# A change to a kernel

A Trainium2 kernel in raw Bass. Each change is traced through the code before it is run; then its result is given, and at the end why.

## The inputs

From the reference program:

~~~python
kernel_name = 'mk_vit_tower_d2_tok_img1024_r4_1f72a9'
~~~

The reference program's inputs, by name, type and shape:

~~~text
x: float32 [64, 3, 168, 168]
L0_tok_pixel_masks: float32 [4, 1, 168, 168]
L0_tok_conv_w: float32 [256, 3, 14, 14]
L0_tok_class_emb: float32 [256]
L0_tok_la_ln_q_g: float32 [256]
L0_tok_la_ln_q_b: float32 [256]
L0_tok_la_wq: float32 [256, 256]
L0_tok_la_ln_kv_g: float32 [256]
L0_tok_la_ln_kv_b: float32 [256]
L0_tok_la_wkv: float32 [256, 512]
L0_tok_la_proj_w: float32 [256, 256]
L0_tok_la_proj_b: float32 [256]
L0_tok_ga_ln_q_g: float32 [256]
L0_tok_ga_ln_q_b: float32 [256]
L0_tok_ga_wq: float32 [256, 256]
L0_tok_ga_ln_kv_g: float32 [256]
L0_tok_ga_ln_kv_b: float32 [256]
L0_tok_ga_wkv: float32 [256, 512]
L0_tok_ga_proj_w: float32 [256, 256]
L0_tok_ga_proj_b: float32 [256]
L0_tok_mod_w: float32 [256, 256]
L0_tok_mod_b: float32 [256]
L0_attn_W_Iq: float32 [128, 256]
L0_attn_W_Ik: float32 [128, 256]
L0_attn_W_Iw: float32 [4, 256]
L0_attn_gate_bias: float32 [4]
L0_attn_head_importance_bias: float32 [16]
L0_attn_W_q: float32 [256, 256]
L0_attn_W_k: float32 [256, 256]
L0_attn_W_v: float32 [256, 256]
L0_attn_W_gv: float32 [256, 256]
L0_attn_W_go: float32 [256, 256]
L0_attn_W_o: float32 [256, 256]
L0_ffn_g1: float32 [256]
L0_ffn_g2: float32 [256]
L0_ffn_Wq: float32 [256, 256]
L0_ffn_Wkc: float32 [64, 256]
L0_ffn_Wvc: float32 [64, 256]
L0_ffn_Wo: float32 [256, 256]
L0_ffn_Wr: float32 [8, 256]
L0_ffn_expert_bias: float32 [8]
L0_ffn_sW1: float32 [256, 256]
L0_ffn_sW2: float32 [256, 256]
L0_ffn_sW3: float32 [256, 256]
L0_ffn_eW1: float32 [8, 256, 256]
L0_ffn_eW2: float32 [8, 256, 256]
L0_ffn_eW3: float32 [8, 256, 256]
L1_attn_W_Q: float32 [8, 256, 32]
L1_attn_W_K: float32 [8, 256, 32]
L1_attn_W_V: float32 [8, 256, 32]
L1_attn_W_G: float32 [256, 256]
L1_attn_W_O: float32 [256, 256]
L1_attn_gn_weight: float32 [256]
L1_attn_gn_bias: float32 [256]
L1_ffn_W1: float32 [1024, 256]
L1_ffn_b1: float32 [1024]
L1_ffn_W2: float32 [256, 1024]
L1_ffn_b2: float32 [256]
~~~

## The kernel

This version passes the check below. Parts that the changes do not touch are left out, as marked.

~~~python
from contextlib import ExitStack
import numpy as np
import concourse.bass as bass
from concourse import mybir
F32 = mybir.dt.float32
ALU = mybir.AluOpType
ACT = mybir.ActivationFunctionType
AX = mybir.AxisListType
P = 128
B = 64
HB = B // 2
T = 17
HW = 16
C = 256
PATCH_K = 588
K_REST = PATCH_K - 4 * P
NJ = 9
ITERS = 8
XC = NJ * P
# ... lines 20 to 27 left out
QC = C // 4
FIXED = T * 256 + T * T * 4 + NJ * C + 2 * T * 16
# ... lines 30 to 39 left out
       ("b1", 8), ("b2", 2)]
VCOL = {}
_n = 0
for _name, _k in VEC:
# ... lines 44 to 50 stand in the diff
    with ctx:
        def sb(name, shape):
            return ctx.enter_context(nc.sbuf_tensor(name, shape, F32))
        sems = {}
        def sem(name):
            if name not in sems:
                sems[name] = ctx.enter_context(nc.semaphore(name))
            return sems[name]
# ... lines 59 to 89 left out
        prodW = take(NJ * C)
        prods = [prodW[:, 0:T * QC], prodW[:, T * QC:2 * T * QC]]
# ... lines 92 to 99 left out
        kv_flat = take(NJ * 2 * KVS)
        kv_raw = kv_flat.rearrange("p (j s n) -> p j s n", j=NJ, s=2)
# ... lines 102 to 113 left out
        sc = take(NJ * 8)
        sm8 = take(8)
        qb8 = take(8)
        st10 = take(10)
# ... lines 118 to 120 left out
        exp_flat = take(9 * 3 * 512)
        w_exp = exp_flat.rearrange("p (e w k n) -> p e w k n", e=9, w=3, k=2)
# ... lines 123 to 126 left out
        w_mqa_flat, w_mo_flat, w_r_flat = take(2 * (C + P + QC)), take(512), take(16)
        w_mqa, w_mo = w2(w_mqa_flat), w2(w_mo_flat)
        w_mq, w_mk, w_mv = w_mqa[:, :, 0:C], w_mqa[:, :, C:C + P], w_mqa[:, :, C + P:C + P + QC]
# ... lines 130 to 135 left out
        w_f1 = exp_flat[:, 0:2048].rearrange("p (k n) -> p k n", k=2)
        w_f2 = exp_flat[:, 2048:4096].rearrange("p (k n) -> p k n", k=8)
        tern = exp_flat[:, 4096:8192]
        w_t1 = tern[:, 0:2048].rearrange("p (k n) -> p k n", k=2)
        w_t2 = tern[:, 2048:4096].rearrange("p (k n) -> p k n", k=8)
        gam = small[:, 400:410]
        hid = qkv_of[0][:, 0:16 * CH].rearrange("p (u k n) -> p u k n", u=2, k=8)
        class Mqa:
            def __init__(self, s):
                at_ = [0]
                def part(n):
                    at_[0] += n
                    return qkv_of[s][:, at_[0] - n:at_[0]]
                self.q = part(2 * NH).rearrange("p (m n) -> p m n", m=2)
                self.k = part(NH)
                self.v_flat = part(8 * QC)
# ... lines 152 to 160 left out
        Y4 = [6, 7, 0, 1]
# ... lines 162 to 168 left out
        NORM_BANKS = {"lnga": X4, "ln0": X4, "ln1": Y4, "rms1": Y4, "rms2": Y4, "ln2": X4, "ln3": X4}
# ... lines 170 to 177 left out
        def _(sp):
# ... lines 179 to 211 left out
            for e in range(9):
                load(w_exp[:, e], a["experts"][:, e], "w_exp_in")
# ... lines 214 to 230 left out
        def _(pe):
# ... lines 232 to 264 left out
            def window_kv(i, drained=()):
                pe.wait_ge(sem("conv_evac"), 6 * i + 6)
                waits(drained)
                for j in range(NJ):
# ... lines 269 to 278 left out
                for j in range(NJ):
# ... lines 280 to 331 left out
            def to_channels(name, s, src, nt, banks, ready, drained=()):
                waits(drained)
                pe.wait_ge(sem(ready), s + 1)
                for g in range((nt + 7) // 8):
                    for t in range(8 * g, min(8 * g + 8, nt)):
                        for r in range(2):
                            last = mm(ps[64 * r:64 * r + 64, banks[g], (t % 8) * QC:(t % 8 + 1) * QC]
                                      .rearrange("p (m b) -> p m b", m=2),
                                      src[:, t, 0:QC], spread[:, r], start=True, stop=True, skip_group_check=True)
# ... lines 341 to 351 left out
            def global_kv(s):
                if s == 0:
# ... lines 354 to 359 left out
                    for q in range(4):
                        for k in range(2):
                            last = mm(ps[32 * q:32 * q + 32, 3, 0:QC], small[:, 16 + 64 * k:16 + 64 * k + 32],
# ... lines 363 to 367 left out
            def class_output(s):
                to_channels("gagg", s, small[:, 272:336].unsqueeze(1), 1, X4, "gatt_done", [("gkv_used", 8 * s + 8)])
# ... lines 370 to 383 left out
            def att0_channels(s):
                to_channels("att0", s, qkv(s, 256), T, Y4, "att0_done", [("win_done", ITERS), ("moe_used", 4 * s)])
            def att0_output(s):
                linear("wo", s, w_o, oT, CH, Y4, lambda c: [("att0_gated", 2 * s + c + 1)], [("att0_used", 3 * s + 3)])
                norm_stats("ln1", s, hT, CH, lambda c: [("wo_used", 4 * s + 2 * c + 2)], [("wo_used", 4 * s + 4)])
            def mqa_scores(s):
                t_ = mqa_of[s]
                linear("mq", s, w_mq, yT, CH, Y4, lambda c: [norm("rms1", s, "out", c + 1)],
                       [norm("ln1", s, "out", 2), ("w_ffn_in", 48)])
                pe.wait_ge(sem("mq_used"), 4 * s + 3)
                for c in range(2):
                    for k in range(2):
                        last = mm(ps[:, Y4[c], 0:CH], w_mk[:, k, :], yT[:, k, cols(s, c)],
                                  start=(k == 0), stop=(k == 1))
                    last.then_inc(sem("mk_ready"), 1)
                for g in range(8):
                    for k in range(2):
                        for j in range(4):
                            last = mm(ps[32 * j:32 * j + T, Y4[2], g * QC:(g + 1) * QC],
# ... lines 403 to 406 left out
                for i in range(HB):
                    for h in range(4):
                        r = 64 * (h % 2)
                        last = mm(ps[32 * h:32 * h + T, Y4[i // 16], (i % 16) * T:(i % 16 + 1) * T],
# ... lines 411 to 414 left out
            def mqa_weigh(s):
# ... lines 416 to 419 left out
                for g in range(8):
                    last = nc.tensor.transpose(ps[:, Y4[2 + g // 4], (g % 4) * P:(g % 4 + 1) * P],
# ... lines 422 to 425 left out
                for g in range(8):
                    for j in range(4):
                        w_ = t_.pT[32 * j:32 * j + T, g, :].rearrange("p (m r t) -> p r m t", m=2, r=2)
                        for r in range(2):
                            last = mm(ps[64 * r:64 * r + 64, Y4[j], 2 * T * g:2 * T * (g + 1)]
# ... lines 431 to 435 left out
            def att1_output(s):
                linear("mo", s, w_mo, oT, CH, Y4, lambda c: [("att1_used", 4 * s + 4)])
                norm_stats("rms2", s, xT, CH, lambda c: [("mo_used", 4 * s + 2 * c + 2)], [("mo_used", 4 * s + 4)])
            def router(s):
                after(pe, *norm("rms2", s, "out", 2))
                for t in range(5):
                    n = min(P, NH - t * P)
                    for k in range(2):
                        c0 = s * NH + t * P
                        last = mm(ps[0:n, Y4[0], t * NEXP:(t + 1) * NEXP], yT[:, k, c0:c0 + n], w_r[:, k, :],
                                  start=(k == 0), stop=(k == 1))
                last.then_inc(sem("logits_ready"), 1)
            def combine(s):
                pe.wait_ge(sem("combine_done"), s + 1)
                cw = small[:, 0:40].rearrange("p (t e) -> p t e", t=5)
                for t in range(5):
                    n = min(P, NH - t * P)
                    last = nc.tensor.transpose(ps[0:NEXP, Y4[1 + t // 4], (t % 4) * P:(t % 4) * P + n],
# ... lines 454 to 459 left out
            def experts(s, c, drained=()):
                base = 36 * s + 18 * c
                waits(drained)
                after(pe, "moe_used", 4 * s + 2 * c)
                for n in range(18 + 2):
                    if n < 18:
                        e, m = n // 2, n % 2
                        if n >= 2:
                            pe.wait_ge(sem("eh_ready"), base + n - 1)
                        for w in range(2):
                            for k in range(2):
                                last = mm(ps[:, 2 + 2 * (n % 2) + w, 0:CH], w_exp[:, e, w, k, m * P:(m + 1) * P],
                                          yT[:, k, cols(s, c)], start=(k == 0), stop=(k == 1))
                            if w == 0 and m == 0 and e < NEXP:
                                mm(ps[:, 6 + e % 2, 0:CH], sel[:, e * P:(e + 1) * P],
                                   cmbT[:, c * CH:(c + 1) * CH], start=True, stop=True)
                        last.then_inc(sem("eup_ready"), 1)
                    if n >= 2:
                        d = n - 2
                        e, k = d // 2, d % 2
                        pe.wait_ge(sem("eh_ready"), base + d + 1)
                        for m in range(2):
                            last = mm(ps[:, m, 0:CH], w_exp[:, e, 2, k, m * P:(m + 1) * P], eh[d % 3],
                                      start=(d == 0), stop=(d == 17))
                        last.then_inc(sem("edown"), 1)
# ... lines 485 to 488 left out
                          [("w_l1_in", 128), norm("ln2", s, "out", 2)])
            def retention_gate(s):
                linear("g", s, w_l1g, xT, CH, X4, lambda c: [], [("qkv2_used", 9 * s + 9)])
# ... lines 492 to 498 stand in the diff
                       [("att2_used", 3 * s + 3), ("gam_used", 1)])
            def mlp(s):
                pe.wait_ge(sem("tern_done"), 1)
# ... lines 502 to 504 left out
                for c in range(2):
                    k0 = 2 * s + c
                    for f in range(8):
                        after(pe, "hid_done", 8 * k0 + f - 3)
                        for k in range(2):
                            last = mm(ps[:, Y4[f % 4], 0:CH], w_t1[:, k, f * P:(f + 1) * P],
# ... lines 511 to 547 left out
            experts(0, 0)
            experts(0, 1)
# ... lines 550 to 554 left out
            retention_gate(0)
            mqa_weigh(1)
            att1_output(1)
            router(1)
# ... lines 559 to 568 stand in the diff
            att2_output(1)
            mlp(1)
        @block.scalar
        def _(act):
# ... lines 573 to 576 left out
            def window_rstd(i):
                act.wait_ge(sem("var10"), i + 1)
                A(st10, st10, ACT.Ln).then_inc(sem("ln10"), 1)
                act.wait_ge(sem("ln10"), i + 1)
                A(st10, st10, ACT.Exp, scale=-0.5).then_inc(sem("rstd10"), 1)
# ... lines 582 to 584 left out
            def conv_evac(i):
                for g in range(2 * NCG):
                    c, m = g // 2, g % 2
                    pc = slice(c * CONV_N, (c + 1) * CONV_N)
                    act.wait_ge(sem("conv_ready"), 6 * i + g + 1)
                    if g == 0:
                        after(act, "sums_ready", i)
                    A(patch_emb[:, m, pc], ps[:, g % 2, 0:CONV_N], ACT.Copy)
# ... lines 593 to 599 stand in the diff
                for j in range(NJ):
                    act.wait_ge(sem("kv_ready"), 9 * i + j + 1)
                    b = 2 + 2 * (j % 2)
# ... lines 603 to 623 left out
            def images_evac(name, s, dst, n, nt, banks, gate=False):
                for g in range((nt + 1) // 2):
# ... lines 626 to 629 left out
                    if gate:
                        A(to[:, :, 0:3 * QC], src[:, :, 0:3 * QC], ACT.Copy)
                        last = A(to[:, :, 3 * QC:4 * QC], src[:, :, 3 * QC:4 * QC], ACT.Sigmoid)
# ... lines 633 to 635 left out
            def channels_evac(name, s, banks):
                for g in range(3):
                    n = min(8, T - 8 * g)
                    act.wait_ge(sem(name + "_ready"), 3 * s + g + 1)
                    c0 = s * NH + 8 * g * HB
                    A(oT[:, :, c0:c0 + n * HB].rearrange("p m (t b) -> p m t b", t=n),
                      ps[:, banks[g], 0:n * QC].rearrange("p (t m b) -> p m t b", t=n, m=2),
                      ACT.Copy).then_inc(sem(name + "_used"), 1)
# ... lines 644 to 675 left out
            def class_output(s):
                act.wait_ge(sem("gagg_ready"), s + 1)
                A(oT[:, :, s * NH:s * NH + HB], ps[:, 2, 0:QC].rearrange("p (m b) -> p m b", m=2),
# ... lines 679 to 688 left out
            def att_exp(name, s, nh, scale):
                act.wait_ge(sem(name + "_max"), s + 1)
                A(S[:, 0:T * T * nh], S[:, 0:T * T * nh], ACT.Exp, scale=scale).then_inc(sem(name + "_exp"), 1)
            def att0_channels(s):
                channels_evac("att0", s, Y4)
# ... lines 694 to 696 left out
            def mqa_scores(s):
                t_ = mqa_of[s]
                for c in range(2):
                    for m in range(2):
                        act.wait_ge(sem("mq_ready"), 4 * s + 2 * c + m + 1)
                        A(t_.q[:, m, c * CH:(c + 1) * CH], ps[:, Y4[2 * c + m], 0:CH],
                          ACT.Copy).then_inc(sem("mq_used"), 1)
                for c in range(2):
                    act.wait_ge(sem("mk_ready"), 2 * s + c + 1)
                    A(t_.k[:, c * CH:(c + 1) * CH], ps[:, Y4[c], 0:CH], ACT.Copy).then_inc(sem("mk_used"), 1)
                act.wait_ge(sem("mv_ready"), s + 1)
                A(t_.v_flat, ps[:, Y4[2], :], ACT.Copy).then_inc(sem("mv_used"), 1)
            def mqa_exp(s):
                t_ = mqa_of[s]
                act.wait_ge(sem("att1_max"), s + 1)
                A(t_.p3[:, :, 0:T], t_.p3[:, :, 0:T], ACT.Exp, scale=QC ** -0.5).then_inc(sem("att1_exp"), 1)
            def mqa_weigh(s):
                t_ = mqa_of[s]
                for b in range(2):
                    act.wait_ge(sem("mpT_ready"), 2 * s + b + 1)
                    A(t_.pT[:, 4 * b:4 * b + 4, :], ps[:, Y4[2 + b], :].rearrange("p (g n) -> p g n", g=4),
                      ACT.Copy).then_inc(sem("mpT_used"), 1)
                for b in range(4):
                    act.wait_ge(sem("att1_ready"), 4 * s + b + 1)
                    to = oT[:, :, s * NH:(s + 1) * NH].rearrange("p m (t g j) -> p m t g j", g=8, j=4)
                    A(to[:, :, :, :, b],
                      ps[:, Y4[b], 0:8 * 2 * T].rearrange("p (b m t) -> p m t b", b=8, m=2),
# ... lines 724 to 729 left out
                act.wait_ge(sem("rw_max"), s + 1)
                A(small[:, 40:80], small[:, 40:80], ACT.Exp).then_inc(sem("rw_exp"), 1)
            def combine(s):
# ... lines 733 to 746 stand in the diff
                images_evac("qkv2", s, qkv(s, 192), 192, T, X4)
            def retention_gate(s):
                for c in range(2):
# ... lines 750 to 752 left out
            def group_norm(s):
                act.wait_ge(sem("gn_var"), s + 1)
                A(S[:, 0:34], S[:, 0:34], ACT.Ln).then_inc(sem("gn_ln"), 1)
                act.wait_ge(sem("gn_ln"), s + 1)
                A(S[:, 0:34], S[:, 0:34], ACT.Exp, scale=-0.5).then_inc(sem("gn_rstd"), 1)
            def mlp(s):
                norm_act("ln3", s, hT, CH, lambda c: [("l1o_used", 4 * s + 2 * c + 2)])
                for c in range(2):
                    k0 = 2 * s + c
                    for f in range(8):
# ... lines 763 to 765 left out
                        A(hid[:, c, f, :], ps[:, Y4[f % 4], 0:CH], ACT.Relu,
# ... lines 767 to 789 left out
            att_exp("att0", 0, 4, 16 ** -0.5)
# ... lines 791 to 804 left out
            att1_output(0)
            att0_qkv(1)
            ln_exp_table()
# ... lines 808 to 814 stand in the diff
            retention_stats(0)
            att0_output(1)
            retention_qkv(0)
            mqa_scores(1)
            mqa_exp(1)
            mqa_weigh(1)
            att1_output(1)
            router(1)
# ... lines 823 to 833 stand in the diff
            mlp(0)
            group_norm(1)
            channels_evac("att2", 1, Y4)
            mlp(1)
        @block.vector
        def _(dve):
# ... lines 840 to 852 left out
            V.memset(ps[:, Y4[2], :], 0.0)
# ... lines 854 to 878 left out
            sc3 = sc.rearrange("p (j h) -> p j h", j=NJ)
            def window_sums(i):
# ... lines 881 to 883 left out
                link(V.tensor_reduce(red_sq, patch_emb.rearrange("p m (j n) -> p m n j", j=NJ), AX.X, ALU.add))
                link(V.tensor_scalar(red, red_sq, 1.0 / NJ, None, ALU.mult))
                V.tensor_copy(yT[:, :, s * NH + r * P:s * NH + (r + 1) * P], red)
# ... lines 887 to 893 stand in the diff
                V.tensor_copy(mean10[:, 0:NJ], kv_raw[:, :, 0, C])
                link(V.tensor_copy(mean10[:, NJ:NJ + 1], st[:, C:C + 1]))
                link(V.tensor_tensor(mean10, mean10, mean10, ALU.mult))
                link(V.tensor_tensor(st10, st[:, 300:310], mean10, ALU.subtract))
                V.tensor_scalar(st10, st10, 0.0, EPS_LN, ALU.max, ALU.add).then_inc(sem("var10"), 1)
                dve.wait_ge(sem("rstd10"), i + 1)
                link(V.scalar_tensor_tensor(out=q_win, in0=st[:, 0:C], scalar=st10[:, NJ:NJ + 1],
                                            in1=bias_row[:, 2 * C:3 * C], op0=ALU.mult, op1=ALU.add))
                prod3 = prodW.rearrange("p (j n) -> p j n", j=NJ)
                V.tensor_tensor(qk_tmp, q_win, bias_row[:, 0:C], ALU.mult)
                link(V.tensor_tensor(prod3, kv_raw[:, :, 0, 0:C],
                                     q_win.unsqueeze(1).to_broadcast([P, NJ, C]), ALU.mult))
                V.tensor_reduce(qb8, qk_tmp.rearrange("p (h d) -> p h d", h=8), AX.X, ALU.add)
                link(V.tensor_reduce(sc, prodW.rearrange("p (a d) -> p a d", d=32), AX.X, ALU.add))
                r9 = st10[:, 0:NJ].unsqueeze(2).to_broadcast([P, NJ, 8])
                link(V.tensor_tensor(sc3, sc3, r9, ALU.mult))
                link(V.tensor_tensor(sc3, sc3, qb8.unsqueeze(1).to_broadcast([P, NJ, 8]), ALU.add))
# ... lines 911 to 916 stand in the diff
                link(V.tensor_tensor(sc3, sc3, qb8.unsqueeze(1).to_broadcast([P, NJ, 8]), ALU.mult))
                link(V.tensor_tensor(sc3, sc3, r9, ALU.mult))
                link(V.tensor_tensor(prodW.rearrange("p (j h d) -> p j h d", j=NJ, h=8),
                                     kv_raw[:, :, 1, 0:C].rearrange("p j (h d) -> p j h d", h=8),
                                     sc3.unsqueeze(3).to_broadcast([P, NJ, 8, 32]), ALU.mult))
                link(V.tensor_reduce(qk_tmp, prodW.rearrange("p (j n) -> p n j", j=NJ), AX.X, ALU.add))
                V.tensor_tensor(aggW[:, i % 4, :], qk_tmp, bias_row[:, C:2 * C], ALU.add).then_inc(sem("win_done"), 1)
                dve.wait_ge(sem("win_done"), i + 1)
            def norm_dve(name, s, src, dst, n, eps, gain=None, drained=()):
# ... lines 926 to 929 left out
                for c in range(2):
# ... lines 931 to 939 left out
                    elif centred:
# ... lines 941 to 945 left out
                        x.append(mark(V.tensor_tensor(
                            dst[:, :, cc], src[:, :, cc],
                            ps[:, banks[2 * c], 0:n].unsqueeze(1).to_broadcast([P, 2, n]), ALU.subtract)))
# ... lines 949 to 952 left out
                for c in range(2):
# ... lines 954 to 956 left out
                    if centred:
                        need(x[c])
                        last = V.tensor_tensor(dst[:, :, cc], dst[:, :, cc],
                                               r.unsqueeze(1).to_broadcast([P, 2, n]), ALU.mult)
# ... lines 961 to 965 left out
            gq = small[:, 144:144 + QC]
            def class_query():
# ... lines 968 to 989 left out
                V.tensor_copy(gq, ps[:, 3, 0:QC]).then_inc(sem("gq_used"), 1)
# ... lines 991 to 1000 left out
            def global_attention(s):
                gkv = qkv(s, 128)[:, 0:HW, :]
                dve.wait_ge(sem("gkv_used"), 8 * s + 8)
                pa = prods[0][:, 0:HW * QC]
# ... lines 1005 to 1007 left out
                link(V.tensor_tensor(pa.rearrange("p (t n) -> p t n", t=HW), gkv[:, :, 0:QC],
                                     gq.unsqueeze(1).to_broadcast([P, HW, QC]), ALU.mult))
                link(V.tensor_reduce(gs, pa.rearrange("p (a d) -> p a d", d=32), AX.X, ALU.add))
                link(V.tensor_reduce(g2, gs.rearrange("p (t h) -> p h t", t=HW), AX.X, ALU.max))
                V.tensor_tensor(gs3, gs3, g2.unsqueeze(1).to_broadcast([P, HW, 2]),
                                ALU.subtract).then_inc(sem("gsc_max"), 1)
                dve.wait_ge(sem("gsc_exp"), s + 1)
                link(V.tensor_reduce(g2, gs.rearrange("p (t h) -> p h t", t=HW), AX.X, ALU.add))
                link(V.reciprocal(gi, g2))
                link(V.tensor_tensor(gs3, gs3, gi.unsqueeze(1).to_broadcast([P, HW, 2]), ALU.mult))
                link(V.tensor_tensor(pa.rearrange("p (t h d) -> p t h d", t=HW, h=2),
                                     gkv[:, :, QC:2 * QC].rearrange("p t (h d) -> p t h d", h=2),
                                     gs3.unsqueeze(3).to_broadcast([P, HW, 2, 32]), ALU.mult))
                V.tensor_reduce(small[:, 272:336], pa.rearrange("p (t n) -> p n t", t=HW), AX.X,
# ... lines 1022 to 1027 left out
            def rotate(x, nh, d, cs, sn):
                xv = x.rearrange("p t (h d) -> p t h d", h=nh)
                pv = prods[0].rearrange("p (t h d) -> p t h d", t=T, h=nh)
                h_ = d // 2
                half = [P, T, nh, h_]
                V.tensor_tensor(pv[:, :, :, 0:h_], xv[:, :, :, h_:d],
                                sn[:, :, 0:h_].unsqueeze(2).to_broadcast(half), ALU.mult)
                link(V.tensor_tensor(pv[:, :, :, h_:d], xv[:, :, :, 0:h_],
# ... lines 1036 to 1043 stand in the diff
                            if t >= 2:
                                need(s_done[t - 2])
                            p_done.append(mark(product(first + t)))
                        if t >= 1:
                            need(p_done[t - 1])
                            s_done.append(mark(reduce(first + t - 1)))
# ... lines 1050 to 1056 stand in the diff
                        prods[t % 2][:, 0:sizes[t] * QC].rearrange("p (k c) -> p k c", c=QC), k_[:, 0:sizes[t], :],
# ... lines 1058 to 1065 stand in the diff
                        prods[t % 2][:, 0:sizes[t] * QC].rearrange("p (k h d) -> p k h d", h=nh, d=d),
                        v_[:, 0:sizes[t], :].rearrange("p k (h d) -> p k h d", h=nh),
                        S[:, t * T * nh:t * T * nh + sizes[t] * nh].rearrange("p (k h) -> p k h", h=nh)
# ... lines 1069 to 1075 stand in the diff
                link(V.tensor_reduce(mx, S[:, 0:T * T * nh].rearrange("p (t k h) -> p t h k", t=T, k=T),
                                     AX.X, ALU.max))
                V.tensor_tensor(s4, s4, mx.unsqueeze(2).to_broadcast([P, T, T, nh]),
                                ALU.subtract).then_inc(sem(name + "_max"), 1)
            def softmax_scale(name, s, nh):
                s4 = S[:, 0:T * T * nh].rearrange("p (t k h) -> p t k h", t=T, k=T)
                ri = prods[0][:, T * nh:2 * T * nh]
                dve.wait_ge(sem(name + "_exp"), s + 1)
                link(V.tensor_reduce(prods[0][:, 0:T * nh].rearrange("p (t h) -> p t h", t=T),
                                     S[:, 0:T * T * nh].rearrange("p (t k h) -> p t h k", t=T, k=T), AX.X, ALU.add))
                link(V.reciprocal(ri, prods[0][:, 0:T * nh]))
                link(V.tensor_tensor(s4, s4, ri.rearrange("p (t h) -> p t h", t=T).unsqueeze(2)
                                     .to_broadcast([P, T, T, nh]), ALU.mult))
            def att0_scores(s):
                q = qkv(s, 256)
                link(V.memset(S, MASKED))
                dve.wait_ge(sem("tab_in"), 64)
                dve.wait_ge(sem("qkv0_used"), 9 * s + 9)
                link(V.tensor_tensor(q[:, :, 128:192], q[:, :, 128:192], q[:, :, 192:256], ALU.mult))
                rotate(q[:, :, 0:64], 4, 16, rope[:, 0], rope[:, 1])
# ... lines 1096 to 1105 stand in the diff
                for b in range(2):
                    dve.wait_ge(sem("msc_ready"), 2 * s + b + 1)
                    half = slice(16 * b, 16 * b + 16)
                    sc_ = ps[:, Y4[b], 0:16 * T].rearrange("p (i k) -> p i k", k=T)
                    link(V.tensor_reduce(t_.top[:, half], sc_, AX.X, ALU.max))
                    last = V.tensor_tensor(t_.p3[:, half, 0:T], sc_,
                                           t_.top[:, half].unsqueeze(2).to_broadcast([P, 16, T]), ALU.subtract)
                last.then_inc(sem("att1_max"), 1)
                dve.wait_ge(sem("att1_exp"), s + 1)
                link(V.tensor_reduce(t_.top, t_.p3[:, :, 0:T], AX.X, ALU.add))
                link(V.reciprocal(t_.inv, t_.top))
                V.tensor_tensor(t_.p3[:, :, 0:T], t_.p3[:, :, 0:T], t_.inv.unsqueeze(2).to_broadcast([P, HB, T]),
                                ALU.mult).then_inc(sem("msc_done"), 1)
            def att2_scores(s):
                q = qkv(s, 192)
                dve.wait_ge(sem("w_l1_in"), 128)
                dve.wait_ge(sem("qkv2_used"), 9 * s + 9)
                rotate(q[:, :, 0:64], 2, 32, xpos[:, 0], xpos[:, 1])
                yield
                rotate(q[:, :, 64:128], 2, 32, xpos[:, 2], xpos[:, 3])
                yield
                yield from scores(q[:, :, 0:64], q[:, :, 64:128], 2, CAUSAL)
                for t in range(T):
                    w = slice(t * T * 2, t * T * 2 + (t + 1) * 2)
                    last = V.tensor_tensor(S[:, w], S[:, w], decay[:, w], ALU.mult)
                link(last)
            def att2_weigh(s):
                q = qkv(s, 192)
                yield from weigh(q[:, :, 128:192], q[:, :, 0:64], 2, CAUSAL)
            def done(name):
                V.memset(prods[0][:, 0:1], 0.0).then_inc(sem(name + "_done"), 1)
            def run(steps_, n=None):
                for i, _ in enumerate(steps_):
                    if n is not None and i + 1 >= n:
                        return
# ... lines 1141 to 1146 left out
            def add_to_h(name, s, banks):
                for c in range(2):
                    for m in range(2):
                        y = hT[:, m, cols(s, c)]
                        dve.wait_ge(sem(name + "_ready"), 4 * s + 2 * c + m + 1)
                        V.tensor_tensor(y, y, ps[:, banks[2 * c + m], 0:CH], ALU.add).then_inc(sem(name + "_used"), 1)
            def att0_output(s):
                add_to_h("wo", s, Y4)
# ... lines 1155 to 1159 left out
            def att1_output(s):
                for c in range(2):
                    for m in range(2):
                        pb = ps[:, Y4[2 * c + m], 0:CH]
# ... lines 1164 to 1168 left out
            def router(s):
# ... lines 1170 to 1173 left out
                cmpA = prods[0][:, 0:320].rearrange("p (t e j) -> p t e j", t=5, e=8)
                cmpB = prods[0][:, 320:640].rearrange("p (t e j) -> p t e j", t=5, e=8)
                rank = prods[0][:, 640:680].rearrange("p (t e) -> p t e", t=5)
# ... lines 1177 to 1179 left out
                V.tensor_copy(small[0:32, 0:40], ps[0:32, Y4[0], 0:40])
                V.tensor_copy(small[32:64, 0:32], ps[32:64, Y4[0], 0:32])
                link(V.tensor_copy(small[64:128, 0:32], ps[64:128, Y4[0], 0:32]))
                link(V.tensor_tensor(rw3, rw3, ebias[:, :].unsqueeze(1).to_broadcast(s58), ALU.add))
                link(V.tensor_reduce(top, rw3, AX.X, ALU.max))
                V.tensor_tensor(rw3, rw3, top.unsqueeze(2).to_broadcast(s58), ALU.subtract).then_inc(sem("lg_max"), 1)
                dve.wait_ge(sem("lg_exp"), s + 1)
                link(V.tensor_reduce(top, rw3, AX.X, ALU.add))
                link(V.reciprocal(inv, top))
                link(V.tensor_tensor(rw3, rw3, inv.unsqueeze(2).to_broadcast(s58), ALU.mult))
                V.tensor_tensor(cmpA, rw3.unsqueeze(2).to_broadcast(s588), rw3.unsqueeze(3).to_broadcast(s588),
                                ALU.is_gt)
                link(V.tensor_tensor(cmpB, rw3.unsqueeze(2).to_broadcast(s588), rw3.unsqueeze(3).to_broadcast(s588),
                                     ALU.is_equal))
                low = lower[:, :].rearrange("p (e j) -> p e j", e=8).unsqueeze(1).to_broadcast(s588)
                link(V.tensor_tensor(cmpB, cmpB, low, ALU.mult))
                link(V.tensor_tensor(cmpA, cmpA, cmpB, ALU.add))
                link(V.tensor_reduce(rank, cmpA, AX.X, ALU.add))
                link(V.tensor_scalar(rank, rank, 2.0, None, ALU.is_lt))
                link(V.tensor_reduce(top, rw3, AX.X, ALU.max))
                V.tensor_tensor(w3, rw3, top.unsqueeze(2).to_broadcast(s58), ALU.subtract).then_inc(sem("rw_max"), 1)
                dve.wait_ge(sem("rw_exp"), s + 1)
                link(V.tensor_tensor(w3, w3, rank, ALU.mult))
                link(V.tensor_reduce(top, w3, AX.X, ALU.add))
                link(V.reciprocal(inv, top))
                V.tensor_tensor(rw3, w3, inv.unsqueeze(2).to_broadcast(s58), ALU.mult).then_inc(sem("combine_done"), 1)
                dve.wait_ge(sem("combine_done"), s + 1)
            def experts(s, c, between):
                base = 36 * s + 18 * c
                for n in range(18):
                    e = n // 2
                    up = ps[:, 3 + 2 * (n % 2), 0:CH]
                    dve.wait_ge(sem("esil_ready"), base + n + 1)
                    after(dve, "edown", base + n - 2)
                    if e < NEXP:
                        link(V.tensor_tensor(emul[n % 2], esil[n % 2], up, ALU.mult))
                        V.tensor_tensor(eh[n % 3], emul[n % 2], ps[:, 6 + e % 2, 0:CH],
                                        ALU.mult).then_inc(sem("eh_ready"), 1)
                    else:
                        V.tensor_tensor(eh[n % 3], esil[n % 2], up, ALU.mult).then_inc(sem("eh_ready"), 1)
                    between(n)
                dve.wait_ge(sem("edown"), base + 18)
# ... lines 1222 to 1228 stand in the diff
                gm = S[:, 100:134].rearrange("p (t h) -> p t h", t=T)
                gv = S[:, 0:34].rearrange("p (t h) -> p t h", t=T)
                p4 = prods[0].rearrange("p (t h d) -> p t h d", t=T, h=2)
# ... lines 1232 to 1240 stand in the diff
            def att2_gated(s):
                for c in range(2):
                    dve.wait_ge(sem("att2_used"), 3 * s + min(3, ((c + 1) * CH - 1) // 256 + 1))
                    dve.wait_ge(sem("g_used"), 4 * s + 4)
                    for m in range(2):
                        y = oT[:, m, cols(s, c)]
                        last = V.tensor_scalar(y, y, v("gn_weight", m), v("gn_bias", m), ALU.mult, ALU.add)
# ... lines 1248 to 1259 stand in the diff
                                ALU.add).then_inc(sem("gam_used"), 1)
                dve.wait_ge(sem("gam_used"), 1)
                link(V.tensor_scalar(gam[:, 4:6], gam[:, 2:4], 0.5, None, ALU.mult))
                link(V.tensor_scalar(gam[:, 6:8], gam[:, 2:4], -0.5, None, ALU.mult))
                for w in range(2):
                    raw, t_ = exp_flat[:, 2048 * w:2048 * (w + 1)], tern[:, 2048 * w:2048 * (w + 1)]
                    link(V.tensor_scalar(t_, raw, gam[:, 6 + w:7 + w], None, ALU.is_lt))
                    last = V.scalar_tensor_tensor(out=t_, in0=raw, scalar=gam[:, 4 + w:5 + w], in1=t_,
                                                  op0=ALU.is_gt, op1=ALU.subtract)
                last.then_inc(sem("tern_done"), 1)
            def final(s, c, m):
                y = hT[:, m, cols(s, c)]
                dve.wait_ge(sem("fc2_ready"), 4 * s + 2 * c + m + 1)
                V.scalar_tensor_tensor(out=y, in0=ps[:, X4[2 * c + m], 0:CH], scalar=v("b2", m), in1=y,
# ... lines 1274 to 1302 stand in the diff
            norm_dve("lnga", 1, yT, xT, LC, EPS_LN, drained=[("proj_ready", 8)])
            att0_output(0)
            global_attention(1)
            mqa_softmax(0)
            class_token(1)
            norm_dve("ln0", 1, hT, xT, CH, EPS_LN, drained=[("gkv_ready", 16)])
            att1_output(0)
# ... lines 1310 to 1318 stand in the diff
            att0_gated(1)
            att0_output(1)
# ... lines 1321 to 1338 stand in the diff
            run(att_w, 8)
            final(0, 0, 0)
            final(0, 0, 1)
# ... lines 1342 to 1348 stand in the diff
            for c in range(2):
                for m in range(2):
                    final(1, c, m)
# ... lines 1352 to 1358 left out
def shape_tables():
# ... lines 1360 to 1373 left out
    gammas = 1.0 - np.exp(np.linspace(np.log(1 / 32.0), np.log(1 / 512.0), 8)).astype(f)
    expo = (np.arange(T)[:, None] - np.arange(T)[None, :]).astype(f)
    d = np.where(expo[None] >= 0, np.exp(expo[None] * np.log(gammas)[:, None, None]), 0.0)
# ... lines 1377 to 1382 left out
def lay_out(i):
# ... lines 1384 to 1415 left out
    a["experts"] = np.stack(ex, 1).reshape(P, 9, 3, 2, C)
# ... lines 1417 to 1420 left out
def kernel(**inputs):
    import concourse.bacc as _bacc
    from concourse.bass_utils import run_bass_kernel_spmd as _run
# ... lines 1424 to 1431 left out
~~~

## The check

Each version is built for the chip and then run in the instruction-level simulator with its race detector on. The run must end, and the outputs must be finite and agree with the reference within bounds. A version can fail by a data race, a semaphore race, a deadlock, NaN or inf, wrong values, a read of memory that it has not written, or a refusal by the build. The simulator fills memory that was never written with NaN and refuses most reads of bytes that still belong to an earlier tile.

## Change 1, to the kernel above

~~~diff
--- before.py
+++ after.py
@@ -44,7 +44,7 @@
     VCOL[_name] = _n
     _n += _k
 NVEC = _n
-CUT_SCORES, CUT_WEIGH = 8, 12
+CUT_SCORES, CUT_WEIGH = (7, 11), (3, 12)
 CAUSAL = [t + 1 for t in range(T)]
 def build(nc, a, out):
     ctx = ExitStack()
@@ -492,7 +492,7 @@
             def att2_channels(s):
                 to_channels("att2", s, qkv(s, 192), T, Y4, "att2_done", [("moe_used", 8)])
                 if s == 0:
-                    pe.wait_ge(sem("gam_sum"), 1)
+                    pe.wait_ge(sem("gam_sum"), 2)
                     mm(ps[:, Y4[3], 0:2], avg[:, :], gam[:, 0:2], start=True, stop=True).then_inc(sem("gam_ready"), 1)
             def att2_output(s):
                 linear("l1o", s, w_l1o, oT, CH, Y4, lambda c: [("att2_gated", 2 * s + c + 1)],
@@ -559,10 +559,10 @@
             combine(1)
             experts(1, 0)
             experts(1, 1)
+            att2_channels(0)
             retention_stats(1)
-            att2_channels(0)
+            att2_output(0)
             retention_qkv(1)
-            att2_output(0)
             retention_gate(1)
             mlp(0)
             att2_channels(1)
@@ -593,7 +593,7 @@
                     A(patch_sq[:, m, pc], ps[:, g % 2, 0:CONV_N], ACT.Square).then_inc(sem("conv_evac"), 1)
                     if g == 0 and i > 0:
                         window_rstd(i - 1)
-                    if g == 3 and i > 0:
+                    if g == 2 and i > 0:
                         window_exp(i - 1)
             def kv_evac(i):
                 after(act, "win_done", i)
@@ -733,14 +733,14 @@
                 act.wait_ge(sem("cmb_ready"), s + 1)
                 A(cmbT[:, 0:512], ps[0:NEXP, Y4[1], :], ACT.Copy)
                 A(cmbT[:, 512:NH], ps[0:NEXP, Y4[2], 0:NH - 512], ACT.Copy).then_inc(sem("cmb_used"), 1)
-            def experts(s, c, exp_at=None, exp=None):
+            def experts(s, c, at_=None, other=None):
                 base = 36 * s + 18 * c
                 for n in range(18):
                     act.wait_ge(sem("eup_ready"), base + n + 1)
                     after(act, "eh_ready", base + n - 1)
                     A(esil[n % 2], ps[:, 2 + 2 * (n % 2), 0:CH], ACT.Silu).then_inc(sem("esil_ready"), 1)
-                    if n == exp_at:
-                        exp()
+                    if n == at_:
+                        other()
             def retention_stats(s):
                 norm_act("ln2", s, hT, CH, lambda c: [("moe_used", 4 * s + 2 * c + 2)])
             def retention_qkv(s):
@@ -808,7 +808,7 @@
             router(0)
             att0_gate(1)
             combine(0)
-            experts(0, 0, 17, lambda: att_exp("att0", 1, 4, 16 ** -0.5))
+            experts(0, 0, 16, lambda: att_exp("att0", 1, 4, 16 ** -0.5))
             experts(0, 1)
             ln_exp_table()
             att0_channels(1)
@@ -823,11 +823,10 @@
             combine(1)
             retention_gate(0)
             experts(1, 0)
-            experts(1, 1)
+            experts(1, 1, 14, lambda: group_norm(0))
             ln_exp_table()
-            group_norm(0)
+            channels_evac("att2", 0, Y4)
             retention_stats(1)
-            channels_evac("att2", 0, Y4)
             retention_qkv(1)
             retention_gate(1)
             ln_exp_table()
@@ -887,7 +886,7 @@
                 link(V.tensor_tensor(red_sq, red, red, ALU.mult))
                 link(V.tensor_tensor(rsq_sum, red_sq[:, 0, :], red_sq[:, 1, :], ALU.add))
                 V.tensor_tensor(sq_sum, patch_sq[:, 0, :], patch_sq[:, 1, :], ALU.add).then_inc(sem("sums_ready"), 1)
-            def window_attention(i):
+            def window_scores(i):
                 dve.wait_ge(sem("stat_ready"), i + 1)
                 dve.wait_ge(sem("kv_evac"), 9 * i + 9)
                 st = ps[:, 6 + i % 2, :]
@@ -911,6 +910,8 @@
                 link(V.tensor_reduce(sm8, sc.rearrange("p (j h) -> p h j", j=NJ), AX.X, ALU.max))
                 V.tensor_tensor(sc3, sc3, sm8.unsqueeze(1).to_broadcast([P, NJ, 8]),
                                 ALU.subtract).then_inc(sem("sc_max"), 1)
+            def window_output(i):
+                r9 = st10[:, 0:NJ].unsqueeze(2).to_broadcast([P, NJ, 8])
                 dve.wait_ge(sem("sc_exp"), i + 1)
                 link(V.tensor_reduce(sm8, sc.rearrange("p (j h) -> p h j", j=NJ), AX.X, ALU.add))
                 link(V.reciprocal(qb8, sm8))
@@ -1036,8 +1037,8 @@
                                      sn[:, :, h_:d].unsqueeze(2).to_broadcast(half), ALU.mult))
                 link(V.tensor_tensor(xv, xv, cs.unsqueeze(2).to_broadcast([P, T, nh, d]), ALU.mult))
                 link(V.tensor_tensor(xv, xv, pv, ALU.add))
-            def weighted(product, reduce, cut):
-                for first, end in ((0, cut), (cut, T)):
+            def weighted(product, reduce, cuts):
+                for first, end in zip((0, *cuts), (*cuts, T)):
                     p_done, s_done = [], []
                     for t in range(end - first + 1):
                         if t < end - first:
@@ -1050,7 +1051,7 @@
                             if t == end - first:
                                 need(s_done[-1])
                             yield
-            def scores(q, k_, nh, sizes, cut=T):
+            def scores(q, k_, nh, sizes, cuts=()):
                 d = QC // nh
                 return weighted(
                     lambda t: V.tensor_tensor(
@@ -1058,8 +1059,8 @@
                         q[:, t, :].unsqueeze(1).to_broadcast([P, sizes[t], QC]), ALU.mult),
                     lambda t: V.tensor_reduce(
                         S[:, t * T * nh:t * T * nh + sizes[t] * nh],
-                        prods[t % 2][:, 0:sizes[t] * QC].rearrange("p (a d) -> p a d", d=d), AX.X, ALU.add), cut)
-            def weigh(v_, o_, nh, sizes, cut=T):
+                        prods[t % 2][:, 0:sizes[t] * QC].rearrange("p (a d) -> p a d", d=d), AX.X, ALU.add), cuts)
+            def weigh(v_, o_, nh, sizes, cuts=()):
                 d = QC // nh
                 return weighted(
                     lambda t: V.tensor_tensor(
@@ -1069,7 +1070,7 @@
                         .unsqueeze(3).to_broadcast([P, sizes[t], nh, d]), ALU.mult),
                     lambda t: V.tensor_reduce(
                         o_[:, t, :], prods[t % 2][:, 0:sizes[t] * QC].rearrange("p (k c) -> p c k", c=QC),
-                        AX.X, ALU.add), cut)
+                        AX.X, ALU.add), cuts)
             def softmax_shift(name, nh):
                 s4 = S[:, 0:T * T * nh].rearrange("p (t k h) -> p t k h", t=T, k=T)
                 mx = prods[0][:, 0:T * nh].rearrange("p (t h) -> p t h", t=T)
@@ -1096,10 +1097,10 @@
                 yield
                 rotate(q[:, :, 64:128], 4, 16, rope[:, 0], rope[:, 1])
                 yield
-                yield from scores(q[:, :, 0:64], q[:, :, 64:128], 4, CAUSAL, cut=CUT_SCORES)
+                yield from scores(q[:, :, 0:64], q[:, :, 64:128], 4, CAUSAL, cuts=CUT_SCORES)
             def att0_weigh(s):
                 q = qkv(s, 256)
-                yield from weigh(q[:, :, 128:192], q[:, :, 0:64], 4, CAUSAL, cut=CUT_WEIGH)
+                yield from weigh(q[:, :, 128:192], q[:, :, 0:64], 4, CAUSAL, cuts=CUT_WEIGH)
             def mqa_softmax(s):
                 t_ = mqa_of[s]
                 link(V.memset(t_.p, 0.0))
@@ -1222,7 +1223,7 @@
                 for m in range(2):
                     y = hT[:, m, cols(s, c)]
                     V.tensor_tensor(y, y, ps[:, m, 0:CH], ALU.add).then_inc(sem("moe_used"), 1)
-            def att2_out(s):
+            def att2_norm(s):
                 q = qkv(s, 192)
                 y4 = q[:, :, 0:64].rearrange("p t (h d) -> p t h d", h=2)
                 shape = [P, T, 2, 32]
@@ -1232,9 +1233,11 @@
                 link(V.tensor_reduce(gm, y4, AX.X, ALU.add))
                 link(V.tensor_scalar(gm, gm, 1.0 / 32, None, ALU.mult))
                 link(V.tensor_tensor(y4, y4, gm.unsqueeze(3).to_broadcast(shape), ALU.subtract))
+                yield
                 link(V.tensor_tensor(p4, y4, y4, ALU.mult))
                 link(V.tensor_reduce(gv, p4, AX.X, ALU.add))
                 V.tensor_scalar(S[:, 0:34], S[:, 0:34], 1.0 / 32, EPS_LN, ALU.mult, ALU.add).then_inc(sem("gn_var"), 1)
+                yield
                 dve.wait_ge(sem("gn_rstd"), s + 1)
                 V.tensor_tensor(y4, y4, gv.unsqueeze(3).to_broadcast(shape), ALU.mult).then_inc(sem("att2_done"), 1)
                 dve.wait_ge(sem("att2_done"), s + 1)
@@ -1248,12 +1251,10 @@
                     link(last)
                     V.tensor_tensor(oT[:, :, cols(s, c)], oT[:, :, cols(s, c)], yT[:, :, cols(s, c)],
                                     ALU.mult).then_inc(sem("att2_gated"), 1)
-            def ternary_mean():
+            def ternary_mean(w):
                 dve.wait_ge(sem("w_f_in"), 32)
-                for w in range(2):
-                    last = V.tensor_reduce(gam[:, w:w + 1], exp_flat[:, 2048 * w:2048 * (w + 1)], AX.X, ALU.add,
-                                           apply_absolute_value=True)
-                last.then_inc(sem("gam_sum"), 1)
+                V.tensor_reduce(gam[:, w:w + 1], exp_flat[:, 2048 * w:2048 * (w + 1)], AX.X, ALU.add,
+                                apply_absolute_value=True).then_inc(sem("gam_sum"), 1)
             def ternary_weights():
                 dve.wait_ge(sem("gam_ready"), 1)
                 V.tensor_scalar(gam[:, 2:4], ps[:, Y4[3], 0:2], 1.0 / 1024, EPS_LN, ALU.mult,
@@ -1274,29 +1275,35 @@
                                        op0=ALU.add, op1=ALU.add).then_inc(sem("final"), 1)
             for i in range(4):
                 window_sums(i)
-                window_attention(i)
+                window_scores(i)
+                window_output(i)
             window_sums(4)
             local_out(0)
             norm_dve("lnga", 0, yT, xT, LC, EPS_LN, drained=[("proj_ready", 4)])
             class_query()
             global_attention(0)
-            window_attention(4)
+            window_scores(4)
+            window_output(4)
             window_sums(5)
             class_token(0)
             norm_dve("ln0", 0, hT, xT, CH, EPS_LN, drained=[("gkv_ready", 8)])
-            att = att0_scores(0)
-            run(att, 2 + CUT_SCORES)
-            window_attention(5)
+            att, att_w = att0_scores(0), att0_weigh(0)
+            run(att, 2 + CUT_SCORES[0])
+            window_scores(5)
+            run(att, CUT_SCORES[1] - CUT_SCORES[0])
+            window_output(5)
             window_sums(6)
             run(att)
             softmax_shift("att0", 4)
-            window_attention(6)
+            window_scores(6)
+            softmax_scale("att0", 0, 4)
+            run(att_w, CUT_WEIGH[0])
+            window_output(6)
             window_sums(7)
-            softmax_scale("att0", 0, 4)
-            att = att0_weigh(0)
-            run(att, CUT_WEIGH)
-            window_attention(7)
-            run(att)
+            run(att_w, CUT_WEIGH[1] - CUT_WEIGH[0])
+            window_scores(7)
+            window_output(7)
+            run(att_w)
             done("att0")
             local_out(1)
             att0_gated(0)
@@ -1310,9 +1317,16 @@
             router(0)
             att = att0_scores(1)
             att_w = att0_weigh(1)
-            experts(0, 0, lambda n: run(att, 1 if n < 17 else None))
-            softmax_shift("att0", 4)
-            experts(0, 1, lambda n: softmax_scale("att0", 1, 4) if n == 0 else run(att_w, 1))
+            def between(n):
+                if n < 16:
+                    run(att, 2 if 2 <= n < 5 else 1)
+                elif n == 16:
+                    run(att)
+                    softmax_shift("att0", 4)
+                else:
+                    softmax_scale("att0", 1, 4)
+            experts(0, 0, between)
+            experts(0, 1, lambda n: run(att_w, 2 if n < 3 else 1))
             run(att_w)
             done("att0")
             norm_dve("ln2", 0, hT, xT, CH, EPS_LN)
@@ -1321,18 +1335,27 @@
             mqa_softmax(1)
             att1_output(1)
             router(1)
-            att = att2_scores(0)
-            experts(1, 0, lambda n: run(att, 2))
-            run(att)
-            att_w = att2_weigh(0)
-            experts(1, 1, lambda n: run(att_w, 1))
-            run(att_w)
-            att2_out(0)
+            att, att_w, att_n = att2_scores(0), att2_weigh(0), att2_norm(0)
+            def between(n):
+                if n < 16:
+                    run(att, 2 if 2 <= n < 5 else 1)
+                else:
+                    run(att)
+                    run(att_w, 2)
+            experts(1, 0, between)
+            def between(n):
+                if n < 12:
+                    run(att_w, 2 if n < 1 else 1)
+                elif n < 15:
+                    run(att_w)
+                    run(att_n, 1)
+                elif n > 15:
+                    ternary_mean(n - 16)
+            experts(1, 1, between)
+            att2_gated(0)
             norm_dve("ln2", 1, hT, xT, CH, EPS_LN)
-            ternary_mean()
-            att2_gated(0)
+            add_to_h("l1o", 0, Y4)
             ternary_weights()
-            add_to_h("l1o", 0, Y4)
             norm_dve("ln3", 0, hT, xT, CH, EPS_LN)
             run(att2_scores(1))
             att_w = att2_weigh(1)
@@ -1342,7 +1365,7 @@
             run(att_w)
             final(0, 1, 0)
             final(0, 1, 1)
-            att2_out(1)
+            run(att2_norm(1))
             att2_gated(1)
             add_to_h("l1o", 1, Y4)
             norm_dve("ln3", 1, hT, xT, CH, EPS_LN)
~~~

### Trace

1. The diff, in order.
- `CUT_SCORES`, `CUT_WEIGH` become pairs.
- PE `att2_channels`: the `gam_sum` wait goes from 1 to 2.
- PE order becomes `att2_channels(0)`, `retention_stats(1)`, `att2_output(0)`, `retention_qkv(1)`.
- ACT: `window_exp(i - 1)` is called at g == 2.
- ACT `experts` takes a generic hook; `att_exp` runs at n = 16, and `group_norm(0)` runs at n = 14 of `experts(1, 1)`; `channels_evac("att2", 0, Y4)` moves ahead of `retention_stats(1)`.
- DVE: `window_attention` is split into `window_scores` and `window_output`, with `r9` rebuilt.
- `weighted` takes a tuple of cuts; `prods` and `S` are touched.
- `att2_out` becomes the generator `att2_norm`.
- `ternary_mean(w)` increments `gam_sum` once per w.
- The DVE program is rearranged: window pieces between att0 pieces, new `between` functions, `att2_gated(0)` earlier, and `add_to_h("l1o", 0, Y4)` before `ternary_weights()`.

2. `weighted` with cuts. For att0 scores, `zip((0, 7, 11), (7, 11, 17))` gives lengths 7, 4 and 6. The yield sits under `t >= 1`, so each segment yields as many times as its length, 17 in all. `run(att, 2 + 7)` takes the two rotate yields and seven score yields, and stops at a segment end, where `need(s_done[-1])` has been met. `run(att, 4)` stops at the second cut. For weigh, 3, then 12 - 3 = 9, then 5 remain. Each window piece enters with the last reduce complete. An empty tuple gives `zip((0,), (17,))`, one segment. The counts hold.

3. Does the window split disturb shared storage? `window_scores(5)` leaves `sc` and `st10` for `window_output(5)`. Between them run att0 scores, which write `prods` and `S`. `prods` is inside `prodW`, but `window_output` rewrites `prodW` from `kv_raw` and `sc3` before reducing it. `sc` comes from its own `take`. `r9` is again a view of `st10`. For window 6, `softmax_scale` and three weigh steps run between the pieces and again write only `prods`, `S` and the q columns. That closes on the separate `take` calls.

4. `window_exp(i - 1)` at g == 2. It follows `window_rstd(i - 1)` at g == 0 on the same ACT queue. DVE increments `sc_max` after `rstd10`, without needing later conv groups of window i. Its earlier work in the program does not depend on conv group 3 of the next window, except `window_sums(i)`, which follows `window_output(i - 1)` in each printed sequence or, for i = 5, follows window 4's output. For i = 4, `window_sums(4)` follows output 3. No cycle shows there.

5. `experts(0, 0)` on DVE. For n < 16 it advances 16 + 3 = 19 yields (n = 2, 3, 4 take two), equal to 2 + 17. n = 16 finishes and runs `softmax_shift`, incrementing `att0_max`. ACT calls `att_exp` after Silu 16, and DVE needs `esil_ready` 17 to reach that point. n = 17: DVE needs `esil_ready` 18, which ACT issues after the exp, and PE supplies up 17 independently of this. `softmax_scale` then finds `att0_exp`. No cycle.

6. `experts(1, 0)`: att2 scores again have 19 yields, done by n = 15; n = 16 runs the decay, then two weigh yields, and n = 17 two more: 4. `experts(1, 1)`: n = 0 takes 2 and n = 1 to 11 take 11, total 17. n = 12 exhausts `att_w` and runs `att_n` to its first yield; n = 13 computes variance and increments `gn_var`; n = 14 waits for `gn_rstd`. ACT calls `group_norm(0)` after Silu 14, and needs `gn_var` 1, given at n = 13. DVE at n = 14 has `esil_ready` base + 15, so ACT is already in `group_norm`. It completes.

7. `ternary_mean(0)` and `(1)` at n = 16 and 17 wait `w_f_in` 32 inside the expert loop. The `exp_flat[:, 0:4096]` columns overlay experts 0 to 2 (1536 columns each). If the load waited for `edown` 72 or `moe_used` 8, DVE would block here, because `eh` 17 is not yet issued. The SP wait is left out, so this remains open and carries no verdict. `gam_sum` reaches 2 with both reduces, matching the new PE wait.

8. PE `att2_channels(0)` waits `moe_used` 8 and `att2_done` 1. DVE increments `att2_done` at n = 14 and `moe_used` 8 at the end of `experts(1, 1)`. The three groups go to Y4[0..2] = banks 6, 7, 0, and the gamma product to Y4[3] = bank 1, incrementing `gam_ready`. ACT evacuates the groups with `channels_evac("att2", 0, Y4)` directly after the table call, so `att2_used` reaches 3. DVE `att2_gated(0)` waits `att2_used` and `g_used` 4 and increments `att2_gated` to 2. `retention_gate(0)` lies earlier on PE and ACT, so that is reachable.

9. PE `retention_stats(1)` and DVE `norm_dve("ln2", 1, ...)` pair on the X4 banks; ACT `retention_stats(1)` follows the evacuation. Each side has reached the same point, so this completes.

10. Can PE `att2_output(0)` then start? Its call ends `[("att2_used", 3 * s + 3), ("gam_used", 1)]`. `att2_used` 3 is met. `gam_used` is incremented by the first `V.tensor_scalar` of `ternary_weights()`, the one that reads `ps[:, Y4[3], 0:2]`. No other printed line increments it.

11. Where is DVE at that time? After `norm_dve("ln2", 1, ...)` comes `add_to_h("l1o", 0, Y4)`, whose first wait is `dve.wait_ge(sem("l1o_ready"), 1)` and whose last is `l1o_ready` 4. Only then comes `ternary_weights()`. The old order had `ternary_weights()` first, which needed only `gam_ready` 1 and so released `gam_used` for PE.

12. The body of `linear` is left out. Could it take the drained wait late enough to escape? Bank Y4[3] is the fourth output (c = 1, m = 1), the one that `gam_used` protects. Even a wait placed just before that output withholds `l1o_ready` 4, and DVE cannot leave `add_to_h` without 4. With the wait at the head, DVE stops at 1. Either placement closes the same loop: PE waits `gam_used` 1, DVE waits `l1o_ready`, and each increment lies behind the other's wait. The Trainium skill's overview page says that each engine has its own instruction stream and synchronises only through semaphores, so a later DVE instruction does not pass a blocked wait.

13. Weighing. The open question in step 7 would also be a hang. The cycle in steps 10 to 12 holds on every schedule and needs no data-dependent event. No earlier race or bad value was found. The forecast is that the run stops with PE in `att2_output(0)` and DVE in `add_to_h("l1o", 0, Y4)`.

Verdict before the run: it deadlocks (chance of passing: 3 in 100).

### Result

The version deadlocked.

~~~text
DeadlockException: Deadlock detected!
simulate(): machine quiescent with 28 timeline(s) still parked — deadlock:
  core 0 I-165: parked on SemWait { wait: SyncWait { sync_type: semaphore, id: 118, ant_name: Some("final"), wait_mode: sem_ge_imm, wait_value: Some(2), wait_reg: None }, receive_overhead_ns: 0 }
  core 0 I-3369: parked on SemWait { wait: SyncWait { sync_type: semaphore, id: 192, ant_name: Some("gam_used"), wait_mode: sem_ge_imm, wait_value: Some(1), wait_reg: None }, receive_overhead_ns: 12 }
  core 0 I-4842: parked on SemWait { wait: SyncWait { sync_type: semaphore, id: 183, ant_name: Some("qkv2_ready"), wait_mode: sem_ge_imm, wait_value: Some(10), wait_reg: None }, receive_overhead_ns: 8 }
[cut]
~~~

## Trying a fix

Steps 10 to 12 found this. The message's I-3369 is parked on `gam_used` 1, the drained wait of `att2_output(0)`; `final` 2 and `qkv2_ready` 10 are other timelines' waits. The list is cut, so the DVE's `l1o_ready` wait is not shown. With PE's wait kept, the `gam_used` increment of `ternary_weights()` has to precede `add_to_h("l1o", 0, Y4)`.

~~~diff
--- before.py
+++ after.py
@@ -1355,6 +1355,6 @@
             att2_gated(0)
             norm_dve("ln2", 1, hT, xT, CH, EPS_LN)
+            ternary_weights()
             add_to_h("l1o", 0, Y4)
-            ternary_weights()
             norm_dve("ln3", 0, hT, xT, CH, EPS_LN)
             run(att2_scores(1))
~~~

`ternary_weights()` needs only `gam_ready` 1, which PE gives in `att2_channels(0)`, so `gam_used` reaches 1 and `att2_output(0)` can fill the `l1o` banks. The stop at `gam_used` also shows that `moe_used` 8 and `gam_sum` 2 were reached, so the early `w_f_in` wait of step 7 did not block. The order of these two calls is the one from before the change. What remains is a race or wrong value past the old stop, which seems unlikely. Chance of passing: 88 in 100.

The patched version passed the check.

The patched version passed, so the cycle on `gam_used` is gone and no later fault shows under the check; it was not run on a chip. The patch cures the fault and keeps PE's wait. It gives up only the change's placing of the `l1o` additions ahead of the ternary passes. `ternary_weights()` could likely also stand before `norm_dve("ln2", 1, hT, xT, CH, EPS_LN)`, as `att2_channels(0)` precedes `retention_stats(1)` on PE.

## Why change 1 failed

The rule comes from the code's semaphores together with the Trainium skill's overview page: each engine has its own stream and synchronises only through semaphores, so an increment placed behind a blocked wait of its own engine never comes if that wait itself depends on it, directly or through a further engine. Before the change, the DVE freed the bank `Y4[3]` in `ternary_weights()` before it waited for any `l1o` output. The same cycle would hang a chip (not run).

The trace in hindsight. Steps 10 to 12 hold and decided it. Step 12 rested on the left-out body of `linear`, but covered both placements of the drained wait, and the parked `gam_used` wait confirms that such a wait is reached. The message names no engine, but the only other printed wait on `gam_used` is the DVE's, which directly follows the DVE instruction that increments it and so would not stay parked.

Step 7 left open whether the weight load waited for the end of the experts. PE had passed `gam_sum` 2 before reaching `gam_used`, so `w_f_in` had reached 32 and that doubt is closed; the patched version keeps those same lines. The yield counts in steps 2, 5 and 6 recount correctly: 7 + 4 + 6, 3 + 9 + 5, 19 by n = 15, and 4 + 13 = 17.

To carry over. When a consumer call is moved ahead of another on one engine, list every increment in the call now behind it and check whether the producer of the moved call waits for one of them, directly or through a further engine, including waits that only free a PSUM bank.
